# Layer-norm look-ahead statistics in norm_ffn_qkv: per-tile columns replaced by one fixed set of small buffers reused by every group

A Trainium2 kernel in raw Bass, reviewed for correctness before it was run.

## The reference

~~~python
import numpy as np
import jax
import jax.numpy as jnp
def _softmax(x, axis=-1):
    return jax.nn.softmax(x, axis=axis)
def _gelu(x):
    return jax.nn.gelu(x, approximate=True)
def _silu(x):
    return jax.nn.silu(x)
def _sigmoid(x):
    return jax.nn.sigmoid(x)
def _layernorm(x, axis=-1, eps=1e-05):
    m = jnp.mean(x, axis=axis, keepdims=True)
    v = jnp.var(x, axis=axis, keepdims=True)
    return (x - m) / jnp.sqrt(v + eps)
def _scatter_add(tgt, idx, src, axis=0):
    return tgt.at[idx].add(src)
def _segment_sum(src, seg, n):
    return jax.ops.segment_sum(src, seg, n)
kernel_name = 'mk_prb_d1_jaxref_r4_0e6463'
def setup_inputs(seed: int=0):
    np.random.seed(seed)
    _w = jnp.asarray
    def _L0_attn_setup():
        import jax, jax.numpy as jnp
        import numpy as np
        EMBED_DIM = 256
        NUM_HEADS = 16
        HEAD_DIM = EMBED_DIM // NUM_HEADS
        ROPE_BASE = 10000.0
        def _rope(t):
            hd = t.shape[-1]
            half = hd // 2
            S = t.shape[2]
            inv_freq = 1.0 / ROPE_BASE ** (jnp.arange(half, dtype=jnp.float32) / half)
            ang = jnp.arange(S, dtype=jnp.float32)[:, None] * inv_freq[None, :]
            cos, sin = (jnp.cos(ang), jnp.sin(ang))
            t1, t2 = (t[..., :half], t[..., half:])
            return jnp.concatenate([t1 * cos - t2 * sin, t1 * sin + t2 * cos], axis=-1)
        def _attention_mc(x, Wq, Wk, Wv, Wo):
            B, S, D = x.shape
            H, hd = (NUM_HEADS, HEAD_DIM)
            q = (x @ Wq.T).reshape(B, S, H, hd).transpose(0, 2, 1, 3)
            k = (x @ Wk.T).reshape(B, S, H, hd).transpose(0, 2, 1, 3)
            v = (x @ Wv.T).reshape(B, S, H, hd).transpose(0, 2, 1, 3)
            q = _rope(q)
            k = _rope(k)
            scale = 1.0 / jnp.sqrt(jnp.float32(hd))
            scores = jnp.einsum('bhqd,bhkd->bhqk', q, k) * scale
            causal = jnp.tril(jnp.ones((S, S), dtype=bool))
            scores = jnp.where(causal, scores, jnp.finfo(scores.dtype).min)
            attn = jax.nn.softmax(scores, axis=-1)
            out = jnp.einsum('bhqk,bhkd->bhqd', attn, v)
            out = out.transpose(0, 2, 1, 3).reshape(B, S, D)
            return out @ Wo.T
        key = jax.random.key(seed)
        ks = jax.random.split(key, 5)
        B, S, D = (2, 512, EMBED_DIM)
        bound = 1.0 / np.sqrt(D)
        x = jax.random.normal(ks[0], (B, S, D), dtype=jnp.float32)
        Wq = jax.random.uniform(ks[1], (D, D), dtype=jnp.float32, minval=-bound, maxval=bound)
        Wk = jax.random.uniform(ks[2], (D, D), dtype=jnp.float32, minval=-bound, maxval=bound)
        Wv = jax.random.uniform(ks[3], (D, D), dtype=jnp.float32, minval=-bound, maxval=bound)
        Wo = jax.random.uniform(ks[4], (D, D), dtype=jnp.float32, minval=-bound, maxval=bound)
        return {'x': x, 'Wq': Wq, 'Wk': Wk, 'Wv': Wv, 'Wo': Wo}
    _L0_attn_in = _L0_attn_setup()
    def _L0_ffn_setup():
        import jax, jax.numpy as jnp
        import numpy as np
        BLOCK = 16
        _GRID = jnp.array([0.0, 0.5, 1.0, 1.5, 2.0, 3.0, 4.0, 6.0], dtype=jnp.float32)
        _MID = jnp.array([0.25, 0.75, 1.25, 1.75, 2.5, 3.5, 5.0], dtype=jnp.float32)
        def fp4_quant_dequant(x):
            shape = x.shape
            xb = x.reshape(shape[:-1] + (shape[-1] // BLOCK, BLOCK))
            scale = jnp.max(jnp.abs(xb), axis=-1, keepdims=True) / 6.0
            scale = jnp.maximum(scale, jnp.float32(1e-12))
            xn = xb / scale
            idx = jnp.searchsorted(_MID, jnp.abs(xn))
            q = _GRID[idx] * jnp.sign(xn) * scale
            return q.reshape(shape)
        def fp4_linear(x, w):
            xq = fp4_quant_dequant(x)
            wq = fp4_quant_dequant(w)
            return jnp.einsum('bsk,nk->bsn', xq, wq)
        key = jax.random.key(seed)
        k1, k2, k3, k4 = jax.random.split(key, 4)
        H, I = (256, 704)
        x = jax.random.normal(k1, (4, 1024, H), dtype=jnp.float32)
        w_gate = jax.random.normal(k2, (I, H), dtype=jnp.float32) * 0.02
        w_up = jax.random.normal(k3, (I, H), dtype=jnp.float32) * 0.02
        w_down = jax.random.normal(k4, (H, I), dtype=jnp.float32) * 0.02
        return {'x': x, 'w_gate': w_gate, 'w_up': w_up, 'w_down': w_down}
    _L0_ffn_in = _L0_ffn_setup()
    _d = {'L0_attn_x': _L0_attn_in['x'], 'L0_attn_Wq': _L0_attn_in['Wq'], 'L0_attn_Wk': _L0_attn_in['Wk'], 'L0_attn_Wv': _L0_attn_in['Wv'], 'L0_attn_Wo': _L0_attn_in['Wo'], 'L0_ffn_w_gate': _L0_ffn_in['w_gate'], 'L0_ffn_w_up': _L0_ffn_in['w_up'], 'L0_ffn_w_down': _L0_ffn_in['w_down']}
    _x0 = _d['L0_attn_x']
    _d['L0_attn_x'] = jax.random.normal(jax.random.fold_in(jax.random.key(seed), 1), (4, 2048, 256), dtype=_x0.dtype)
    del _x0
    return _d
def reference(L0_attn_x, L0_attn_Wq, L0_attn_Wk, L0_attn_Wv, L0_attn_Wo, L0_ffn_w_gate, L0_ffn_w_up, L0_ffn_w_down):
    def _L0_attn_ref(x, Wq, Wk, Wv, Wo):
        import jax, jax.numpy as jnp
        import numpy as np
        EMBED_DIM = 256
        NUM_HEADS = 16
        HEAD_DIM = EMBED_DIM // NUM_HEADS
        ROPE_BASE = 10000.0
        def _rope(t):
            hd = t.shape[-1]
            half = hd // 2
            S = t.shape[2]
            inv_freq = 1.0 / ROPE_BASE ** (jnp.arange(half, dtype=jnp.float32) / half)
            ang = jnp.arange(S, dtype=jnp.float32)[:, None] * inv_freq[None, :]
            cos, sin = (jnp.cos(ang), jnp.sin(ang))
            t1, t2 = (t[..., :half], t[..., half:])
            return jnp.concatenate([t1 * cos - t2 * sin, t1 * sin + t2 * cos], axis=-1)
        def _attention_mc(x, Wq, Wk, Wv, Wo):
            B, S, D = x.shape
            H, hd = (NUM_HEADS, HEAD_DIM)
            q = (x @ Wq.T).reshape(B, S, H, hd).transpose(0, 2, 1, 3)
            k = (x @ Wk.T).reshape(B, S, H, hd).transpose(0, 2, 1, 3)
            v = (x @ Wv.T).reshape(B, S, H, hd).transpose(0, 2, 1, 3)
            q = _rope(q)
            k = _rope(k)
            scale = 1.0 / jnp.sqrt(jnp.float32(hd))
            scores = jnp.einsum('bhqd,bhkd->bhqk', q, k) * scale
            causal = jnp.tril(jnp.ones((S, S), dtype=bool))
            scores = jnp.where(causal, scores, jnp.finfo(scores.dtype).min)
            attn = jax.nn.softmax(scores, axis=-1)
            out = jnp.einsum('bhqk,bhkd->bhqd', attn, v)
            out = out.transpose(0, 2, 1, 3).reshape(B, S, D)
            return out @ Wo.T
        return _attention_mc(x, Wq, Wk, Wv, Wo)
    def _L0_ffn_ref(x, w_gate, w_up, w_down):
        import jax, jax.numpy as jnp
        import numpy as np
        BLOCK = 16
        _GRID = jnp.array([0.0, 0.5, 1.0, 1.5, 2.0, 3.0, 4.0, 6.0], dtype=jnp.float32)
        _MID = jnp.array([0.25, 0.75, 1.25, 1.75, 2.5, 3.5, 5.0], dtype=jnp.float32)
        def fp4_quant_dequant(x):
            shape = x.shape
            xb = x.reshape(shape[:-1] + (shape[-1] // BLOCK, BLOCK))
            scale = jnp.max(jnp.abs(xb), axis=-1, keepdims=True) / 6.0
            scale = jnp.maximum(scale, jnp.float32(1e-12))
            xn = xb / scale
            idx = jnp.searchsorted(_MID, jnp.abs(xn))
            q = _GRID[idx] * jnp.sign(xn) * scale
            return q.reshape(shape)
        def fp4_linear(x, w):
            xq = fp4_quant_dequant(x)
            wq = fp4_quant_dequant(w)
            return jnp.einsum('bsk,nk->bsn', xq, wq)
        gate = fp4_linear(x, w_gate)
        y = fp4_linear(x, w_up)
        h = jax.nn.silu(gate) * y
        return fp4_linear(h, w_down)
    x = L0_attn_x
    xn = _layernorm(x, axis=-1)
    x = x + _L0_attn_ref(xn, L0_attn_Wq, L0_attn_Wk, L0_attn_Wv, L0_attn_Wo) + _L0_ffn_ref(xn, L0_ffn_w_gate, L0_ffn_w_up, L0_ffn_w_down)
    return x
_drawn_inputs = setup_inputs
def setup_inputs(seed=0):
    import zlib
    import numpy as np
    out = dict(_drawn_inputs(seed))
    spreads = {}
    factors = {'L0_attn_Wq': 7.254, 'L0_attn_Wk': 6.983}
    for name, (base, spread) in spreads.items():
        noise = np.random.default_rng([zlib.crc32(name.encode()), seed]).standard_normal(out[name].shape)
        drawn = base * np.exp(spread * noise) if base else spread * noise
        out[name] = jnp.asarray(drawn.astype(out[name].dtype))
    for name, factor in factors.items():
        out[name] = (out[name] * factor).astype(out[name].dtype)
    return out
~~~

## The kernel before

This version passed the check below.

Parts that the change does not touch are left out, as marked.

~~~python
from contextlib import ExitStack
import numpy as np
import concourse.bass as bass
from concourse import mybir
from concourse.bass import ds
ALU = mybir.AluOpType
ACT = mybir.ActivationFunctionType
F32 = mybir.dt.float32
I32 = mybir.dt.int32
BF16 = mybir.dt.bfloat16
AX = mybir.AxisListType
P = 128
BATCH, SEQ, DIM, HEADS, INNER = 4, 2048, 256, 16, 704
HEAD = DIM // HEADS
KT = DIM // P
GROUP = 512
GT = GROUP // P
TILES = BATCH * SEQ // P
GROUPS = BATCH * SEQ // GROUP
HG = 4
HGS = HEADS // HG
GU = 2 * INNER
IT = -(-INNER // P)
FP4_BLOCK = 16
FP4_DOWN = 1.0 - 2.0 ** -21
LN_EPS = 1e-5
MASK = -3.0e38
PARTS = 3
TERMS = PARTS * (PARTS + 1) // 2
ROWS = TERMS * HEAD
ROWS_M = ROWS + PARTS
VW = 2 * HEAD
QB = SEQ // GROUP
KB = SEQ // P
ITERS = HGS * BATCH
LEAD = 0.52
ONE_PAIR = float(np.array([0x3F803F80], np.uint32).view(np.float32)[0])
WEIGH_AT, WEIGH_STEPS = 3, 2
ORDER = ("stssttsststtssttsstsssstsststsststsssrtststststststostssstststssttststststsststssttsstststssstss"
# ... lines 40 to 56 left out
MAGIC = 2.0 ** 22
def fp4_scaled(nc, link, src, amax, nscale, inv, scaled, between=None):
# ... lines 59 to 61 left out
    if between is not None:
        between()
    link(nc.vector.tensor_scalar(nscale, amax, -1.0 / 6.0, -1e-12, ALU.mult, ALU.min))
    link(nc.vector.reciprocal(inv, nscale))
    return nc.vector.scalar_tensor_tensor(out=scaled.rearrange("p (n b) -> p n b", b=FP4_BLOCK), in0=blocks,
                                          scalar=-FP4_DOWN, in1=inv.unsqueeze(2).broadcast_to(shape),
                                          op0=ALU.mult, op1=ALU.mult)
def fp4_rounded(nc, link, scaled, magic, nscale, out, between=None):
    shape = [out.shape[0], out.shape[1] // FP4_BLOCK, FP4_BLOCK]
    link(nc.vector.scalar_tensor_tensor(out=scaled, in0=magic, scalar=1.25 * MAGIC, in1=scaled,
                                        op0=ALU.max, op1=ALU.add))
    link(nc.vector.scalar_tensor_tensor(out=scaled, in0=magic, scalar=1.25 * MAGIC, in1=scaled,
                                        op0=ALU.max, op1=ALU.subtract))
    if between is not None:
        between()
    return nc.vector.tensor_tensor(out.rearrange("p (n b) -> p n b", b=FP4_BLOCK),
                                   scaled.rearrange("p (n b) -> p n b", b=FP4_BLOCK),
                                   nscale.unsqueeze(2).broadcast_to(shape), ALU.mult)
FP4_LINKS = 5
def norm_ffn_qkv(nc, d, x_all, woT, identf):
    with ExitStack() as ctx:
        def sb(name, shape, dtype=F32):
            return ctx.enter_context(nc.sbuf_tensor(name, shape, dtype))
        def sem(name):
            return ctx.enter_context(nc.semaphore(name))
        gu = ctx.enter_context(nc.psum_tensor("gu", [P, 2, 3 * 512], F32))
        misc = ctx.enter_context(nc.psum_tensor("misc", [P, 2, 512], F32))
        wqkvT = sb("wqkvT_sb", [P, KT, 3 * DIM])
        wguT = sb("wguT", [P, KT, GU])
        wdT = sb("wdT", [P, IT, DIM])
        stats = sb("stats", [P, TILES, 6])
        mean = sb("mean", [P, TILES])
        std = sb("std", [P, TILES])
        var = sb("var", [P, TILES])
        rstd = sb("rstd", [P, TILES])
        nmr = sb("nmr", [P, TILES])
        xn = sb("xn", [P, GT, DIM])
        xq = sb("xq", [P, GT, DIM])
        xT = sb("xT", [P, 2 * KT, GROUP])
        silu = sb("silu", [P, 2, INNER])
        hid = sb("hid", [P, INNER])
        hq = sb("hq", [P, 2, IT * P])
        hT = sb("hT", [P, 2, IT, P])
        amax = sb("amax", [P, 6 * DIM // FP4_BLOCK])
        scale = sb("scale", [P, 6 * DIM // FP4_BLOCK])
        inv = sb("inv", [P, 6 * DIM // FP4_BLOCK])
        nscale = sb("nscale", [P, 2, INNER // FP4_BLOCK])
        scaled = sb("scaled", [P, 2, INNER])
        magic = sb("magic", [P, 2, INNER])
        raw = sb("raw", [P, 4, GROUP])
        turned = sb("turned", [P, 4, GROUP])
        cs = sb("cs", [P, 2, GROUP])
        parts = sb("parts", [P, PARTS, 4, GROUP], BF16)
        vt = sb("vt", [P, HGS, GT, HG, VW])
        wd_raw = sb("wd_raw", [P, KT, INNER])
# ... lines 117 to 133 left out
        next_stats = sem("next_stats")
        next_var = sem("next_var")
        next_std = sem("next_std")
        next_recip = sem("next_recip")
        next_ln = sem("next_ln")
        pool_link = sem("pool_link")
        pool_passed = sem("pool_passed1")
        xn_ready = sem("xn_ready")
        scaled_ready = sem("scaled_ready")
        magic_ready = sem("magic_ready")
# ... lines 144 to 163 left out
        GU_ROWS = slice(0, 5), slice(5, GU // P)
        HALF, HALVES = GT // 2, 2
        QUANTISED = GT + HALVES
        ahead = [("x", 0), ("x", 1)] + [("qk", f) for f in range(4)]
        lead = [(*job, 0) for job in ahead] + [("v", 0, 0), ("xq", 0, 0), ("xq", 1, 0)] + [("wd", i, 0) for i in (0, 2, 4, 5)]
        BEFORE_XQ = lead.index(("xq", 0, 0))
# ... lines 170 to 179 left out
        LEAD = len(lead)
        job_no = {None: numbered(lead), True: numbered(jobs(True)), False: numbered(jobs(False))}
        BANK_JOBS = len(job_no[True]) // 2
# ... lines 183 to 192 left out
        hT_flat = hT[:].rearrange("p a b c -> p (a b c)")
        weights = [(gate_rows[0], flat[0], hT_flat, flat[2]), (gate_rows[1], flat[1], flat[3], scale[:]),
                   (wd_raw[:].rearrange("p k i -> p (k i)"), flat[0], hT_flat, flat[2])]
        def wait_full(eng, g, more, job):
# ... lines 197 to 201 left out
        def wait_last_taken(eng, g, more, jobs):
            last = {job_no[more][job] % 2: job for job in sorted(jobs, key=lambda job: job_no[more][job])}
            for job in last.values():
                wait_taken(eng, g, more, job)
        @block.sync
        def _(sp):
            xr = d["x"].rearrange("(t p) k -> p t k", p=P)
            wr = d["w_gu"].rearrange("(r p) k -> p r k", p=P)
            sp.dma_start(x_all[:, 0:GT, :], xr[:, 0:GT, :]).then_inc(x_first, 16)
            for n, rows in enumerate(GU_ROWS):
                sp.dma_start(wgu_raw[:, rows, :], wr[:, rows, :]).then_inc(gu_loaded[n], 16)
            sp.dma_start(wd_raw[:], d["w_down"].rearrange("(r p) k -> p r k", p=P)).then_inc(w_loaded, 16)
            def angles(g):
                sp.dma_start(cs[:, 0, :], d["cos"][:, ds(g * GROUP, GROUP)]).then_inc(cs_loaded, 16)
                sp.dma_start(cs[:, 1, :], d["sin"][:, ds(g * GROUP, GROUP)]).then_inc(cs_loaded, 16)
            def store_part(g, p):
                for f in range(4):
                    first = HEAD // 2 * (f % 2)
                    place = (PARTS - 1 - p if f // 2 else p) * HEAD + first
                    dst = d["qkp"][f // 2, :, ds(g, 1), place:place + HEAD // 2].rearrange(
                        "h g e a c -> h (g e a) c")
                    sp.dma_start(dst, parts[:, p, f, :]).then_inc(parts_stored, 16)
            def group(g, more):
# ... lines 225 to 229 left out
                for t in range(1, GT):
                    wait_taken(sp, g, more, ("v", t, 0))
                    sp.sem_inc(sp_passed, 1)
                sp.dma_start(d["vscr"][:, ds(g, 1)].rearrange("h g p c -> p (h g) c"),
                             vt[:].rearrange("p h t a b -> p h (t a b)")).then_inc(v_stored, 16)
                await_on(sp, sp_passed, part2_ready, g + 1)
# ... lines 236 to 239 left out
            for g in range(1, GROUPS):
                sp.dma_start(x_all[:, g * GT:(g + 1) * GT, :], xr[:, g * GT:(g + 1) * GT, :]).then_inc(x_loaded, 16)
            sp.dma_start(woT[:], d["woT"].rearrange("(t p) n -> p t n", p=P)).then_inc(wo_loaded, 16)
            with sp.Fori(0, GROUPS - 1) as g:
# ... lines 244 to 249 left out
        def _(pe):
# ... lines 251 to 254 left out
            def job(g, more, kind, t, ahead):
# ... lines 256 to 269 left out
                if kind == "x":
                    pe.wait_ge(xn_ready, group * GT + HALF * (t + 1))
                elif kind == "xq":
                    pe.wait_ge(xq_ready, group * 2 + t + 1)
# ... lines 274 to 309 left out
            pe.wait_ge(qkv_loaded, 2 * 16)
            for kind, t, ahead in lead[:BEFORE_XQ]:
                job(None, None, kind, t, ahead)
            pe.wait_ge(w_quantised, 2)
            for k in range(KT):
                turn_gate(k)
            for kind, t, ahead in lead[BEFORE_XQ:]:
                job(None, None, kind, t, ahead)
            pe.wait_ge(w_taken, KT)
            pe.wait_ge(pads_set, 2)
            wait_taken(pe, None, None, ("xq", 0, 0))
            with pe.Fori(0, GROUPS - 1) as g:
                for kind, t, ahead in jobs(True):
                    job(g, True, kind, t, ahead)
            for kind, t, ahead in jobs(False):
                job(GROUPS - 1, False, kind, t, ahead)
        @block.scalar
        def _(act):
            def norm(g, t):
                nc.scalar.activation(xn[:, t, :], x_all[:, ds(g * GT + t, 1), :].rearrange("p a b -> p (a b)"),
                                     ACT.Identity, scale=rstd[:, ds(g * GT + t, 1)],
                                     bias=nmr[:, ds(g * GT + t, 1)]).then_inc(xn_ready, 1)
            def deviation(tiles, done):
                act.wait_ge(var_ready, done)
                nc.scalar.activation(std[:, tiles], var[:, tiles], ACT.Sqrt).then_inc(std_ready, 1)
            act.dma_start(identf[:], d["identf"]).then_inc(qkv_loaded, 16)
            act.dma_start(wqkvT[:], d["wqkvT"].rearrange("(t p) n -> p t n", p=P)).then_inc(qkv_loaded, 16)
            deviation(slice(0, GT), 1)
            act.wait_ge(ln_ready, 1)
            for t in range(GT):
                norm(0, t)
            def weight_magnitude(n):
                piece, room, magic_room, _ = weights[n]
                w = piece.shape[1]
                act.wait_ge(w_scaled, n + 1)
                nc.scalar.activation(magic_room[:, 0:w], room[:, 0:w], ACT.Abs, scale=MAGIC).then_inc(w_magic, 1)
            def take_gate(k):
                act.wait_ge(w_turned, k + 1)
                nc.scalar.copy(wguT[:, k, :], gu[:, k, 0:GU]).then_inc(w_taken, 1)
            def take(g, more, kind, t, ahead):
                group = ahead if g is None else g + ahead
                bank = misc[:, bank_use(g, more, (kind, t, ahead))[0], :]
                wait_full(act, g, more, (kind, t, ahead))
                if kind in ("x", "xq"):
                    k0 = 0 if kind == "x" else KT
                    dst = xT[:, k0:k0 + KT, t * HALF * P:(t + 1) * HALF * P]
                    src = bank.rearrange("p (k c) -> p k c", c=HALF * P)
                elif kind == "qk":
                    if t == 0:
# ... lines 359 to 376 left out
            def magnitude(n, par, w):
                act.wait_ge(scaled_ready, n + 1)
                nc.scalar.activation(magic[:, par, 0:w], scaled[:, par, 0:w], ACT.Abs, scale=MAGIC).then_inc(magic_ready, 1)
            def group(g, more):
                def taken(kind, *tiles, ahead=0):
                    for t in tiles:
                        if more or not ahead:
                            take(g, more, kind, t, ahead)
                def norms(*tiles):
                    for u in tiles:
                        if more:
                            norm(g + 1, u)
                def gate(t):
                    act.wait_ge(gu_full, g * GT + t + 1)
                    nc.scalar.activation(silu[:, t % 2, :], gu[:, t % 2, 0:INNER], ACT.Silu).then_inc(silu_ready, 1)
                def magnitude_h(t):
                    magnitude(g * QUANTISED + HALVES + t, t % 2, INNER)
                def magnitude_x(half):
                    if more:
                        magnitude(g * QUANTISED + HALVES + GT + half, half, HALF * DIM)
                if more:
                    act.wait_ge(next_var, g + 1)
                    nc.scalar.activation(std[:, ds((g + 1) * GT, GT)], var[:, ds((g + 1) * GT, GT)], ACT.Sqrt
                                         ).then_inc(next_std, 1)
                gate(0)
                if more:
                    act.wait_ge(next_ln, g + 1)
                norms(0, 1, 2)
                taken("v", 1)
                magnitude_h(0)
                gate(1)
                gate(2)
                taken("h0", 0)
                taken("h1", 0)
                magnitude_h(1)
                act.wait_ge(rope_ready, g + 2)
                act.wait_ge(parts_stored, g * (PARTS * 4 * 16) + 1)
                nc.scalar.copy(parts[:, 0, :, :], raw[:]).then_inc(part1_ready, 1)
                gate(3)
                magnitude_h(2)
                taken("v", 2)
                norms(3)
# ... lines 419 to 449 left out
            take_gate(0)
            magnitude(1, 1, HALF * DIM)
            take_gate(1)
            lead_taken(("xq", 0), ("xq", 1))
            weight_magnitude(2)
            lead_taken(("wd", 0), ("wd", 2), ("wd", 4), ("wd", 5))
            with act.Fori(0, GROUPS - 1) as g:
                group(g, True)
            group(GROUPS - 1, False)
        @block.gpsimd
        def _(pool):
            nc.gpsimd.memset(vt[:], 1.0).then_inc(vt_set, 1)
            for s, n in ((bank_free[0], 1), (bank_free[1], 1), (gu_free, 2), (turned_ready, 1), (rope_ready, 1),
                         (rest_ready, 1), (part3_ready, 1), (parts_stored, 1), (v_stored, 1)):
                pool.sem_inc(s, n)
            POOL_LINKS = 11
            def variance_and_scale(j):
                done = [j * POOL_LINKS]
                at = ds((j + 1) * GT, GT)
                even, odd = stats[:, at, 0:3], stats[:, at, 3:6]
                m, sd, v, r, n = (a[:, at] for a in (mean, std, var, rstd, nmr))
                def linked(ins):
                    done[0] = done[0] + 1
                    ins.then_inc(pool_link, 1)
                    await_on(pool, pool_passed, pool_link, done[0])
                await_on(pool, pool_passed, next_stats, j + 1)
                linked(nc.gpsimd.tensor_tensor(m, even[:, :, 1], odd[:, :, 1], ALU.add))
                linked(nc.gpsimd.tensor_tensor(n, even[:, :, 1], odd[:, :, 1], ALU.subtract))
                linked(nc.gpsimd.tensor_tensor(v, even[:, :, 2], odd[:, :, 2], ALU.add))
                linked(nc.gpsimd.tensor_tensor(n, n, n, ALU.mult))
                linked(nc.gpsimd.tensor_scalar(n, n, 0.25, LN_EPS, ALU.mult, ALU.add))
                linked(nc.gpsimd.tensor_scalar(v, v, 1.0 / DIM, None, ALU.mult))
                linked(nc.gpsimd.tensor_scalar(m, m, -0.5, None, ALU.mult))
                nc.gpsimd.tensor_tensor(v, v, n, ALU.add).then_inc(next_var, 1)
                await_on(pool, pool_passed, next_recip, j + 1)
                linked(nc.gpsimd.tensor_tensor(n, r, r, ALU.mult))
                linked(nc.gpsimd.tensor_tensor(n, n, v, ALU.mult))
                linked(nc.gpsimd.tensor_scalar(n, n, -0.5, 1.5, ALU.mult, ALU.add))
                linked(nc.gpsimd.tensor_tensor(r, r, n, ALU.mult))
                nc.gpsimd.tensor_tensor(n, m, r, ALU.mult).then_inc(next_ln, 1)
            with pool.Fori(0, GROUPS - 1) as j:
                variance_and_scale(j)
        @block.vector
        def _(dve):
            link = Chain(dve, dve_chain)
            nc.vector.memset(hq[:, :, INNER:IT * P], 0.0).then_inc(pads_set, 1)
            def scale_w(n):
                piece, room, _, scales = weights[n]
                w = piece.shape[1]
                b = w // FP4_BLOCK
                fp4_scaled(nc, link, piece, amax[:, 0:b], scales[:, 0:b], inv[:, 0:b], room[:, 0:w]).then_inc(w_scaled, 1)
            def round_w(n):
                piece, room, magic_room, scales = weights[n]
                w = piece.shape[1]
                dve.wait_ge(w_magic, n + 1)
                fp4_rounded(nc, link, room[:, 0:w], magic_room[:, 0:w], scales[:, 0:w // FP4_BLOCK], piece
                            ).then_inc(w_quantised, 1)
                dve.wait_ge(w_quantised, n + 1)
            def statistics(tiles):
                for t in tiles:
                    last = nc.vector.bn_stats(stats[:, t, :], x_all[:, t, :])
                link(last)
            def next_statistics(g):
                for t in range(GT):
                    at = ds(g * GT + t, 1)
                    last = nc.vector.bn_stats(stats[:, at, :].rearrange("p a b -> p (a b)"),
                                              x_all[:, at, :].rearrange("p a b -> p (a b)"))
                last.then_inc(next_stats, 1)
            def variances(tiles):
                at = slice(tiles.start, tiles.stop)
                even, odd = stats[:, at, 0:3], stats[:, at, 3:6]
                m, sd, v, r, n = (a[:, at] for a in (mean, std, var, rstd, nmr))
                nc.vector.tensor_tensor(m, even[:, :, 1], odd[:, :, 1], ALU.add)
                nc.vector.tensor_tensor(sd, even[:, :, 1], odd[:, :, 1], ALU.subtract)
                link(nc.vector.tensor_tensor(v, even[:, :, 2], odd[:, :, 2], ALU.add))
                nc.vector.tensor_scalar(m, m, 0.5, None, ALU.mult)
                nc.vector.tensor_scalar(v, v, 1.0 / DIM, LN_EPS, ALU.mult, ALU.add)
                link(nc.vector.scalar_tensor_tensor(out=sd, in0=sd, scalar=0.25, in1=sd, op0=ALU.mult, op1=ALU.mult))
                nc.vector.tensor_tensor(v, v, sd, ALU.add).then_inc(var_ready, 1)
            def reciprocals(tiles, done):
                m, sd, v, r, n = (a[:, tiles.start:tiles.stop] for a in (mean, std, var, rstd, nmr))
                dve.wait_ge(std_ready, done)
                link(nc.vector.reciprocal(r, sd))
                link(nc.vector.tensor_tensor(n, r, r, ALU.mult))
                link(nc.vector.tensor_tensor(n, n, v, ALU.mult))
                link(nc.vector.tensor_scalar(n, n, -0.5, 1.5, ALU.mult, ALU.add))
                link(nc.vector.tensor_tensor(r, r, n, ALU.mult))
                nc.vector.scalar_tensor_tensor(out=n, in0=m, scalar=-1.0, in1=r, op0=ALU.mult,
                                               op1=ALU.mult).then_inc(ln_ready, 1)
            def scaled_to(n, par, src, between=None):
                w = src.shape[1]
# ... lines 541 to 550 left out
            def scale_x(g, n, half, between=None):
                dve.wait_ge(xn_ready, g * GT + HALF * (half + 1))
                scaled_to(n, half, halves_of(xn, half), between)
            def round_x(n, half, before=None):
# ... lines 555 to 557 left out
            LOW, HIGH = slice(0, 4, 2), slice(1, 4, 2)
            def spread(c, n):
                return cs[:, c, :].unsqueeze(1).broadcast_to([P, n, GROUP])
            def rope_products(g, more):
# ... lines 562 to 564 left out
                dve.wait_ge(cs_loaded, g * 32 + 32)
                nc.vector.tensor_tensor(turned[:, LOW, :], raw[:, HIGH, :], spread(1, 2), ALU.mult)
                link(nc.vector.tensor_tensor(turned[:, HIGH, :], raw[:, LOW, :], spread(1, 2), ALU.mult))
                nc.vector.tensor_tensor(raw[:], raw[:], spread(0, 4), ALU.mult).then_inc(turned_ready, 1)
            def rope_sums(g):
                dve.wait_ge(turned_ready, g + 2)
                nc.vector.tensor_tensor(raw[:, LOW, :], raw[:, LOW, :], turned[:, LOW, :], ALU.subtract)
                nc.vector.tensor_tensor(raw[:, HIGH, :], raw[:, HIGH, :], turned[:, HIGH, :],
                                        ALU.add).then_inc(rope_ready, 1)
            def second_rest(g):
                dve.wait_ge(part1_ready, g + 1)
                nc.vector.tensor_tensor(turned[:], raw[:], parts[:, 0, :, :], ALU.subtract).then_inc(rest_ready, 1)
            def third_part(g):
                dve.wait_ge(part2_ready, g + 1)
                nc.vector.tensor_tensor(parts[:, 2, :, :], turned[:], parts[:, 1, :, :],
                                        ALU.subtract).then_inc(part3_ready, 1)
            def scale_h(g, t):
                n = g * QUANTISED + HALVES + t
                dve.wait_ge(silu_ready, g * GT + t + 1)
                dve.wait_ge(scaled_ready, n)
                nc.vector.tensor_tensor(hid[:], silu[:, t % 2, :], gu[:, t % 2, INNER:GU], ALU.mult).then_inc(gu_free, 1)
                dve.wait_ge(gu_free, g * GT + t + 3)
                scaled_to(n, t % 2, hid[:])
# ... lines 588 to 591 left out
            def add_down(g, more, t):
                b, _ = bank_use(g, more, ("down", t, 0))
                wait_full(dve, g, more, ("down", t, 0))
                xt = x_all[:, ds(g * GT + t, 1), :].rearrange("p a b -> p (a b)")
                nc.vector.tensor_tensor(xt, misc[:, b, 0:DIM], xt, ALU.add).then_inc(bank_free[b], 1)
            dve.wait_ge(x_first, 16)
            statistics(range(0, GT))
# ... lines 599 to 607 left out
            scale_x(0, 0, 0)
            scale_x(0, 1, 1)
            round_x(0, 0)
            round_x(1, 1)
            dve.wait_ge(w_loaded, 16)
            dve.wait_ge(xq_ready, 2)
            scale_w(2)
            dve.wait_ge(x_loaded, (GROUPS - 1) * 16)
            next_statistics(1)
            round_w(2)
            rope_products(0, None)
            first = link.n
            per_group = FP4_LINKS * (GT + 2) + 1
            def group(g, more, further):
                link.enter(g * per_group + first)
                ahead = g * QUANTISED + HALVES + GT
                rope_sums(g)
                if further:
                    next_statistics(g + 2)
                if more:
                    at = ds((g + 1) * GT, GT)
                    dve.wait_ge(next_std, g + 1)
                    nc.vector.reciprocal(rstd[:, at], std[:, at]).then_inc(next_recip, 1)
                scale_h(g, 0)
                round_h(g, more, 0)
                scale_h(g, 1)
                scale_h(g, 2)
                round_h(g, more, 1)
                round_h(g, more, 2, lambda: add_down(g, more, 0))
                scale_h(g, 3)
                second_rest(g)
                add_down(g, more, 1)
                if more:
                    scale_x(g + 1, ahead, 0)
                round_h(g, more, 3)
                if more:
                    round_x(ahead, 0, g)
                    scale_x(g + 1, ahead + 1, 1, lambda: add_down(g, more, 2))
                else:
                    add_down(g, more, 2)
                third_part(g)
# ... lines 649 to 657 left out
def attention_plan():
# ... lines 659 to 686 left out
    scores += [("weigh", m, *steps[m]) for m in range(n + 1 - WEIGH_STEPS, n + 1)]
    plan, rows, outs, scored, at = [], [], 0, 0, 0
    for letter in ORDER:
        if letter == "s":
# ... lines 691 to 697 left out
        else:
            plan.append(events[at])
            at += 1
            if at < len(events) and events[at][0] == "top":
                rows.append(("row", *events[at][1:]))
                plan.append(events[at])
                at += 1
    assert scored == len(scores) and at == len(events) and outs == QB and not rows
    for qb in range(QB):
        start = next(n for n, e in enumerate(plan) if e[0] == "scores" and e[3] == qb)
# ... lines 708 to 712 left out
def slot_free(it, n, per_iteration, slots):
    if n >= slots:
        return it * per_iteration + n + 1
    last = max(m for m in range(per_iteration - slots, per_iteration) if m % slots == n)
    return it * per_iteration + last - per_iteration + 1 + slots
SUM_ROWS, SPLIT, LAST = QB * HEADS, (BATCH - 2) * QB, (BATCH - 1) * QB
def load_sums(sp, d, dst, b, loaded):
# ... lines 720 to 735 left out
def split_recips(pool, nc, links, base, rest, parts):
    nc.gpsimd.tensor_copy(parts[0], rest).then_inc(links, 1)
    pool.wait_ge(links, base + 1)
    nc.gpsimd.tensor_tensor(rest, rest, parts[0], ALU.subtract).then_inc(links, 1)
    pool.wait_ge(links, base + 2)
    nc.gpsimd.tensor_copy(parts[1], rest).then_inc(links, 1)
    pool.wait_ge(links, base + 3)
    return nc.gpsimd.tensor_tensor(parts[2], rest, parts[1], ALU.subtract)
def attention(nc, d, identf, qs0, ks0, ahead, sums, pickb, recips):
    plan, STEPS = attention_plan()
    HEAD_STEPS = HG * STEPS
    SCORE_SLOTS, TILE_SLOTS, PROB_STEPS = 3, 4, 2 * WEIGH_STEPS
    PROB_SLOTS = PROB_STEPS * HG
    ROW_COLS, ROW_LANDS = HG * PARTS * GT, HG * 16
    ahead_places = {e: n for n, e in enumerate(e for e in plan if e[0] in ("tile", "row") and e[-1])}
    places = {more: ring_places(plan, more) for more in (True, False)}
    AHEAD_USES, USES = len(ahead_places), len(places[True])
# ... lines 753 to 762 left out
    with ExitStack() as ctx:
        def sb(name, shape, dtype=F32):
            return ctx.enter_context(nc.sbuf_tensor(name, shape, dtype))
        def sem(name):
            return ctx.enter_context(nc.semaphore(name))
        score = ctx.enter_context(nc.psum_tensor("score", [P, SCORE_SLOTS, GROUP], F32))
        acc = ctx.enter_context(nc.psum_tensor("acc", [P, GROUP], F32))
        tile = ctx.enter_context(nc.psum_tensor("tile", [P, TILE_SLOTS, GROUP], F32))
# ... lines 771 to 816 left out
        def _(sp):
            def stack(buf, which, it, c, loaded):
                src = d["qkp"][which].rearrange("h g e a c -> (h g) e a c")[ds(it * QB + c, 1)].rearrange(
                    "a e h c -> (a e) h c")
                row = 0
# ... lines 822 to 826 left out
            def v_load(par, it):
                src = d["vscr"].rearrange("h g p c -> (h g) p c")[ds(it * QB, QB)]
                sp.dma_start(vs[par][:].rearrange("p g t h e -> p g (t h e)"),
                             src.rearrange("g p c -> p g c")).then_inc(v_loaded[par], 16)
# ... lines 831 to 836 left out
            def store(it, e):
                qb = e[1]
                await_on(sp, sp_passed, acc_taken, it * QB + qb + 2)
                dst = d["oscr"].rearrange("h g p c -> (h g) p c")[ds(it * QB + qb, 1)]
                sp.dma_start(dst.rearrange("a p c -> (a p) c"), acc_sb[:, qb % 2, :]).then_inc(out_stored[qb % 2], 16)
            def place_row(it, par, more, e):
# ... lines 843 to 862 left out
            def iteration(it, par, more):
                last = QB - 1
                for e in plan:
                    if e[0] == "row" and (more or not e[-1]):
                        place_row(it, (par + e[-1]) % 2, more, e)
                        if more is False and e[1] == last - 1:
                            for stored in out_stored:
                                await_on(sp, sp_passed, stored, it * (QB // 2 * 16) + 1)
# ... lines 871 to 873 left out
                    elif e[0] == "out":
                        if more is False and e[1] == last:
                            keep_recips()
                        store(it, e)
# ... lines 878 to 902 left out
        def _(pe):
# ... lines 904 to 907 left out
            def max_tile(it, more, i, par, e):
# ... lines 909 to 918 left out
                mm.then_inc(tile_full, 1)
            def max_row(it, more, at, e):
                if it is None:
                    pe.wait_ge(identb_ready, 2)
                pe.wait_ge(top_ready, at * QB + e[1] + 1)
                bank = tile_slot(it, more, e)
                nc.tensor.matmul(bank[:, 0:P], top_parts[:, e[1], :], identb[:],
# ... lines 926 to 978 left out
        def _(act):
# ... lines 980 to 986 left out
            def exponentials(it, e):
# ... lines 988 to 992 left out
                nc.scalar.activation(prob[:, k % PROB_SLOTS, 0:width], score[:, k % SCORE_SLOTS, 0:width],
                                     ACT.Exp, scale=HEAD ** -0.5).then_inc(probs_ready, 1)
            def take_acc(it, e):
                act.wait_ge(pv_done, it * STEPS + e[1] + 1 + PROB_STEPS)
# ... lines 997 to 1008 left out
        def _(pool):
# ... lines 1010 to 1016 left out
            TOP_LINKS = 3
            def split_maxima(number, qb):
# ... lines 1019 to 1021 left out
                await_on(pool, pool_passed, topm_ready, number + 1)
                nc.gpsimd.tensor_copy(part[:, :, :, 0], m).then_inc(pool_links, 1)
                await_on(pool, pool_passed, pool_links, done + 1)
                nc.gpsimd.tensor_tensor(r, m, part[:, :, :, 0], ALU.subtract).then_inc(pool_links, 1)
                await_on(pool, pool_passed, pool_links, done + 2)
                nc.gpsimd.tensor_copy(part[:, :, :, 1], r).then_inc(pool_links, 1)
                await_on(pool, pool_passed, pool_links, done + 3)
                nc.gpsimd.tensor_tensor(part[:, :, :, 2], r, part[:, :, :, 1], ALU.subtract).then_inc(top_ready, 1)
            def iteration(it, more):
                for e in plan:
# ... lines 1032 to 1043 left out
        def _(dve):
# ... lines 1045 to 1050 left out
            def reduce_tile(it, more, e):
# ... lines 1052 to 1057 left out
                for h in range(heads):
                    head = bank[:, h * width:(h + 1) * width]
                    last = nc.vector.tensor_tensor_reduce(
                        out=head, in0=head, in1=mask[:, GROUP - width:GROUP],
                        scale=1.0, scalar=MASK, op0=ALU.add, op1=ALU.max, accum_out=top[:, j, h0 + h, c:c + 1])
                last.then_inc(tile_taken, 1)
            def maxima(it, more, number, qb):
                n, _ = place(it, more, last_tile[qb])
# ... lines 1066 to 1093 left out
            dve.wait_ge(sums_loaded, (BATCH - 1) * QB * 16)
            nc.vector.reciprocal(sums, sums).then_inc(recips_ready, 1)
def out_projection(nc, d, x_all, woT, ahead, pickb, recips, out):
    FIRST = len(ahead)
    Y_SLOTS = 4
    with ExitStack() as ctx:
        def sb(name, shape, dtype=F32):
            return ctx.enter_context(nc.sbuf_tensor(name, shape, dtype))
        def sem(name):
            return ctx.enter_context(nc.semaphore(name))
        spread = ctx.enter_context(nc.psum_tensor("o_spread", [P, 2, KT, GROUP], F32))
        prod = ctx.enter_context(nc.psum_tensor("o_prod", [P, GT, 512], F32))
# ... lines 1106 to 1179 left out
        def _(dve):
            def scale(g):
                if g >= FIRST:
                    dve.wait_ge(att_loaded[g - FIRST], HGS * 16)
                if g >= 2:
                    dve.wait_ge(prod_full, (g - 1) * GT)
                for k in range(KT):
                    dve.wait_ge(spread_full, g * KT + k + 1)
                    nc.vector.tensor_tensor(scaledT[g % 2][:, k, :], attT[g][:, k, :], spread[:, g % 2, k, :],
                                            ALU.mult).then_inc(scaled_ready, 1)
            scale(0)
            scale(1)
            for g in range(GROUPS):
                if g >= Y_SLOTS:
                    dve.wait_ge(y_stored[g % Y_SLOTS], g // Y_SLOTS * 16)
                for t in range(GT):
                    dve.wait_ge(prod_full, g * GT + t + 1)
                    nc.vector.tensor_tensor(y[g % Y_SLOTS][:, t, :], prod[:, t, 0:DIM], x_all[:, g * GT + t, :],
                                            ALU.add).then_inc(prod_taken, 1)
                if g + 2 < GROUPS:
                    scale(g + 2)
                if g < GT:
                    if not g:
                        dve.wait_ge(sums_loaded, QB * 16)
                    piece = sums[:, g * P:(g + 1) * P]
                    nc.vector.reciprocal(piece, piece).then_inc(recips_ready, 1)
def program(nc, d, out):
    d["qkp"] = nc.dram_tensor("qkp", [2, HGS, GROUPS, PARTS * HEAD, HG, GROUP], BF16).ap()
    d["vscr"] = nc.dram_tensor("vscr", [HGS, GROUPS, P, GT * HG * VW], F32).ap()
    d["oscr"] = nc.dram_tensor("oscr", [HGS, GROUPS, P, GROUP], F32).ap()
    d["rscr"] = nc.dram_tensor("rscr", [PARTS, BATCH, QB, HEADS, GROUP], BF16).ap()
    with nc.sbuf_tensor("x_all", [P, TILES, DIM], F32) as x_all, nc.sbuf_tensor("woT_sb", [P, KT, DIM], F32) as woT, \
            nc.sbuf_tensor("identf_sb", [P, P], F32) as identf:
        norm_ffn_qkv(nc, d, x_all, woT, identf)
        with nc.sbuf_tensor("qs0", [P, HG, SEQ], BF16) as qs0, nc.sbuf_tensor("ks0", [P, HG, SEQ], BF16) as ks0, \
                nc.sbuf_tensor("pickb", [PARTS * HEADS, DIM], BF16) as pickb, \
                nc.sbuf_tensor("recips", [PARTS * HEADS, SPLIT, GROUP], BF16) as recips:
# ... lines 1217 to 1222 left out
def constants():
# ... lines 1224 to 1234 left out
    return {"spread": spread, "cos": np.tile(cos, (1, BATCH)), "sin": np.tile(sin, (1, BATCH)).astype(np.float32), "mask": mask,
# ... lines 1236 to 1239 left out
def kernel(L0_attn_x, L0_attn_Wq, L0_attn_Wk, L0_attn_Wv, L0_attn_Wo, L0_ffn_w_gate, L0_ffn_w_up, L0_ffn_w_down):
# ... lines 1241 to 1252 left out
    d = {k: nc.dram_tensor(f"in_{k}", v.shape, mybir.dt.from_np(v.dtype), kind="ExternalInput").ap()
         for k, v in a.items()}
    out = nc.dram_tensor("out", (BATCH * SEQ, DIM), F32, kind="ExternalOutput").ap()
# ... lines 1256 to 1259 left out
~~~

## The change

The look-ahead layer norm of group g+1 used to index `stats`, `mean`, `var`, `std`, `rstd` and `nmr` with a loop register. The change gives it one fixed set of buffers (`stats1`, `mean1`, `var1`, `std1`, `square1`, `rstd1`, `nmr1`), so VectorE, GpSimd and ScalarE use static addresses inside their loops. A separate `square1` takes over the scratch role of `nmr`, so that scale and bias stay intact until ScalarE has normalised the group. A wait on `next_var` in VectorE keeps `stats1` until GpSimd has consumed it. Group 0 keeps the old buffers.

~~~diff
--- before.py
+++ after.py
@@ -94,8 +94,11 @@
         std = sb("std", [P, TILES])
         var = sb("var", [P, TILES])
         rstd = sb("rstd", [P, TILES])
         nmr = sb("nmr", [P, TILES])
+        stats1 = sb("stats1", [P, GT, 6])
+        mean1, var1, std1, square1, rstd1, nmr1 = (sb(name, [P, GT]) for name in
+                                                   ("mean1", "var1", "std1", "square1", "rstd1", "nmr1"))
         xn = sb("xn", [P, GT, DIM])
         xq = sb("xq", [P, GT, DIM])
         xT = sb("xT", [P, 2 * KT, GROUP])
         silu = sb("silu", [P, 2, INNER])
@@ -324,21 +327,20 @@
             for kind, t, ahead in jobs(False):
                 job(GROUPS - 1, False, kind, t, ahead)
         @block.scalar
         def _(act):
-            def norm(g, t):
+            def norm(g, t, scales=rstd1, biases=nmr1):
                 nc.scalar.activation(xn[:, t, :], x_all[:, ds(g * GT + t, 1), :].rearrange("p a b -> p (a b)"),
-                                     ACT.Identity, scale=rstd[:, ds(g * GT + t, 1)],
-                                     bias=nmr[:, ds(g * GT + t, 1)]).then_inc(xn_ready, 1)
+                                     ACT.Identity, scale=scales[:, t:t + 1], bias=biases[:, t:t + 1]).then_inc(xn_ready, 1)
             def deviation(tiles, done):
                 act.wait_ge(var_ready, done)
                 nc.scalar.activation(std[:, tiles], var[:, tiles], ACT.Sqrt).then_inc(std_ready, 1)
             act.dma_start(identf[:], d["identf"]).then_inc(qkv_loaded, 16)
             act.dma_start(wqkvT[:], d["wqkvT"].rearrange("(t p) n -> p t n", p=P)).then_inc(qkv_loaded, 16)
             deviation(slice(0, GT), 1)
             act.wait_ge(ln_ready, 1)
             for t in range(GT):
-                norm(0, t)
+                norm(0, t, rstd, nmr)
             def weight_magnitude(n):
                 piece, room, magic_room, _ = weights[n]
                 w = piece.shape[1]
                 act.wait_ge(w_scaled, n + 1)
@@ -395,10 +397,9 @@
                     if more:
                         magnitude(g * QUANTISED + HALVES + GT + half, half, HALF * DIM)
                 if more:
                     act.wait_ge(next_var, g + 1)
-                    nc.scalar.activation(std[:, ds((g + 1) * GT, GT)], var[:, ds((g + 1) * GT, GT)], ACT.Sqrt
-                                         ).then_inc(next_std, 1)
+                    nc.scalar.activation(std1[:], var1[:], ACT.Sqrt).then_inc(next_std, 1)
                 gate(0)
                 if more:
                     act.wait_ge(next_ln, g + 1)
                 norms(0, 1, 2)
@@ -464,29 +465,28 @@
                 pool.sem_inc(s, n)
             POOL_LINKS = 11
             def variance_and_scale(j):
                 done = [j * POOL_LINKS]
-                at = ds((j + 1) * GT, GT)
-                even, odd = stats[:, at, 0:3], stats[:, at, 3:6]
-                m, sd, v, r, n = (a[:, at] for a in (mean, std, var, rstd, nmr))
+                even, odd = stats1[:, :, 0:3], stats1[:, :, 3:6]
+                m, v, q, r, n = (a[:] for a in (mean1, var1, square1, rstd1, nmr1))
                 def linked(ins):
                     done[0] = done[0] + 1
                     ins.then_inc(pool_link, 1)
                     await_on(pool, pool_passed, pool_link, done[0])
                 await_on(pool, pool_passed, next_stats, j + 1)
                 linked(nc.gpsimd.tensor_tensor(m, even[:, :, 1], odd[:, :, 1], ALU.add))
-                linked(nc.gpsimd.tensor_tensor(n, even[:, :, 1], odd[:, :, 1], ALU.subtract))
+                linked(nc.gpsimd.tensor_tensor(q, even[:, :, 1], odd[:, :, 1], ALU.subtract))
                 linked(nc.gpsimd.tensor_tensor(v, even[:, :, 2], odd[:, :, 2], ALU.add))
-                linked(nc.gpsimd.tensor_tensor(n, n, n, ALU.mult))
-                linked(nc.gpsimd.tensor_scalar(n, n, 0.25, LN_EPS, ALU.mult, ALU.add))
+                linked(nc.gpsimd.tensor_tensor(q, q, q, ALU.mult))
+                linked(nc.gpsimd.tensor_scalar(q, q, 0.25, LN_EPS, ALU.mult, ALU.add))
                 linked(nc.gpsimd.tensor_scalar(v, v, 1.0 / DIM, None, ALU.mult))
                 linked(nc.gpsimd.tensor_scalar(m, m, -0.5, None, ALU.mult))
-                nc.gpsimd.tensor_tensor(v, v, n, ALU.add).then_inc(next_var, 1)
+                nc.gpsimd.tensor_tensor(v, v, q, ALU.add).then_inc(next_var, 1)
                 await_on(pool, pool_passed, next_recip, j + 1)
-                linked(nc.gpsimd.tensor_tensor(n, r, r, ALU.mult))
-                linked(nc.gpsimd.tensor_tensor(n, n, v, ALU.mult))
-                linked(nc.gpsimd.tensor_scalar(n, n, -0.5, 1.5, ALU.mult, ALU.add))
-                linked(nc.gpsimd.tensor_tensor(r, r, n, ALU.mult))
+                linked(nc.gpsimd.tensor_tensor(q, r, r, ALU.mult))
+                linked(nc.gpsimd.tensor_tensor(q, q, v, ALU.mult))
+                linked(nc.gpsimd.tensor_scalar(q, q, -0.5, 1.5, ALU.mult, ALU.add))
+                linked(nc.gpsimd.tensor_tensor(r, r, q, ALU.mult))
                 nc.gpsimd.tensor_tensor(n, m, r, ALU.mult).then_inc(next_ln, 1)
             with pool.Fori(0, GROUPS - 1) as j:
                 variance_and_scale(j)
         @block.vector
@@ -510,11 +510,10 @@
                     last = nc.vector.bn_stats(stats[:, t, :], x_all[:, t, :])
                 link(last)
             def next_statistics(g):
                 for t in range(GT):
-                    at = ds(g * GT + t, 1)
-                    last = nc.vector.bn_stats(stats[:, at, :].rearrange("p a b -> p (a b)"),
-                                              x_all[:, at, :].rearrange("p a b -> p (a b)"))
+                    last = nc.vector.bn_stats(stats1[:, t, :],
+                                              x_all[:, ds(g * GT + t, 1), :].rearrange("p a b -> p (a b)"))
                 last.then_inc(next_stats, 1)
             def variances(tiles):
                 at = slice(tiles.start, tiles.stop)
                 even, odd = stats[:, at, 0:3], stats[:, at, 3:6]
@@ -622,13 +621,13 @@
                 link.enter(g * per_group + first)
                 ahead = g * QUANTISED + HALVES + GT
                 rope_sums(g)
                 if further:
+                    dve.wait_ge(next_var, g + 1)
                     next_statistics(g + 2)
                 if more:
-                    at = ds((g + 1) * GT, GT)
                     dve.wait_ge(next_std, g + 1)
-                    nc.vector.reciprocal(rstd[:, at], std[:, at]).then_inc(next_recip, 1)
+                    nc.vector.reciprocal(rstd1[:], std1[:]).then_inc(next_recip, 1)
                 scale_h(g, 0)
                 round_h(g, more, 0)
                 scale_h(g, 1)
                 scale_h(g, 2)
~~~

## The check

The check is the build for the chip, then a run in the instruction-level simulator with its race detector on. The run must end, and the outputs must be finite and agree with the reference within bounds. The ways it can end:

A. it passes
B. a data race: two accesses to the same memory (SBUF, PSUM or DRAM) that nothing orders, a PSUM bank conflict among them
C. a semaphore race: a wait that different increments can meet, or an increment or clear that is not ordered with a wait and can change what the wait sees
D. deadlock or hang: instructions wait on each other for ever, whether the build finds the cycle, the simulator stops, or the run times out
E. NaN or inf turns up in an output or on the way
F. wrong values: finite, but they differ from the reference by more than the check allows
G. a read of memory that was never written or still holds another tile's data, or an access out of bounds
H. the build refuses the kernel: no space, an operand or instruction that the hardware rules do not allow, or a check of the builder such as low-precision accumulation
I. the chip stops the program with an error

## The review, before the run

Each value that had its own columns per group now shares one buffer across 15 trips. The question for each buffer is what orders its rewrite after the last read of the trip before.

**`stats1`.** VectorE writes it and GpSimd reads it in three linked instructions. The rewrite follows `dve.wait_ge(next_var, g + 1)`, and `next_var` rises only after those links. Safe.

**`var1`.** ScalarE's Sqrt reads it, and GpSimd reads it in the linked `q, q, v`. GpSimd passes `next_recip >= j+1` before trip j+1. That follows VectorE's wait on `next_std`, hence the Sqrt. Safe.

**`std1`.** ScalarE rewrites it after `next_var >= g+2`. GpSimd reaches that only after `next_recip >= g+1`, which signals the end of VectorE's read. Safe.

**`rstd1`.** VectorE rewrites it after `next_std >= g+2`. ScalarE raises that after `norms(3)` of group g in its own order, and after it waited for `next_ln >= g+1`. This covers both the `norm` reads and GpSimd's last read of `r`. Safe.

**`nmr1`.** It is now written only by the final multiply, after `next_recip`, which by the same chain follows the previous group's norms. Safe.

**`square1`.** Its last reader, `r, r, q`, is linked. Safe.

**`mean1`.** This deserves the least trust. Trip j ends with `nc.gpsimd.tensor_tensor(n, m, r, ALU.mult).then_inc(next_ln, 1)`, which reads `m` and is not `linked`. Trip j+1 opens with `await_on(pool, pool_passed, next_stats, j + 1)`, then `linked(nc.gpsimd.tensor_tensor(m, even[:, :, 1], odd[:, :, 1], ALU.add))`, which overwrites `m`.

- For j=0 the second trip needs `next_stats >= 2`. VectorE raises it in `next_statistics(2)`, which stands before `reciprocal(rstd1[:], std1[:])` in group 0.
- The final multiply of trip 0 needs `next_recip >= 1`, which comes from that later reciprocal. So `next_stats >= 2` says nothing about the multiply.
- The last link awaited in trip 0 is number 11, on `r, r, q`, one instruction before the multiply. GpSimd never waits for `next_ln`.
- Only program order separates this read from the write. Before the change the two trips used different columns, so the missing wait was harmless.

Whether program order is enough is the doubtful point. The same lanes are involved, so the values would probably survive on the chip. The Trainium skill, "GPSIMD Engine Reference", says completion gates only those that wait on the semaphore and does not hold back the next Pool instruction.

The passing code treats such reuse as needing a wait:
- `rope_products` links the second `turned` product before overwriting `raw`, although the third instruction reads nothing that the second wrote.
- `scale_h` holds `dve.wait_ge(scaled_ready, n)` before it rewrites `hid`.

Both are same-engine write-after-read waits. No unsynchronised case is visible in the old code.

**Counts.** `linked` runs 7 + 4 = 11 times, equal to `POOL_LINKS`. `next_stats` gets 1 + 14 = 15 increments for 15 trips. `next_var`, `next_std`, `next_recip` and `next_ln` each get 15.

**Deadlock.** The new `next_var` wait in group g needs only `next_stats >= g+1`, raised in the lead or in group g-1, and the previous trip's `next_recip`. There is no cycle.

**Shapes and space.** `scales[:, t:t + 1]` is [P, 1], and group 0 passes `rstd, nmr` at columns 0 to 3. `stats1[:, t, :]` is [P, 6]. The additions are 192 bytes per partition. The visible buffers come to roughly 200 KB against 208 KiB.

**Numerics and unwritten reads.** The arithmetic is unchanged, and every new buffer is written before it is read.

The likeliest failure is a reported write-after-read race on `mean1` between consecutive GpSimd trips.

A 0.35, B 0.57, C 0.02, D 0.02, E 0.005, F 0.01, G 0.005, H 0.015, I 0.005

Forecast: B

## The result

The version failed with a data race.

~~~text
RaceCondition: Single-core race (core 0)
WRITE(mean1) without proper synchronization with prior op READ(mean1) which is Pool instruction #19, but this WRITE is only synchronized with Pool instructions through #18.
Prior Instruction I-979 :  PL TensorTensor out=[dt.float32@nmr1_set:[[4, 128], [1, 4]]] in=[dt.float32@mean1_set:[[4, 128], [1, 4]], dt.float32@rstd1_set:[[4, 128], [1, 4]]] op=AluOpType.mult  update:S[next_ln]++1
Current Instruction I-919 :  PL TensorTensor out=[dt.float32@mean1_set:[[4, 128], [1, 4]]] in=[dt.float32@stats1_set+1:[[24, 128], [6, 4]], dt.float32@stats1_set+4:[[24, 128], [6, 4]]] op=AluOpType.add  update:S[pool_link]++1
~~~

## The repair

A later version passed the same check. Against the failing version:

~~~diff
--- before.py
+++ after.py
@@ -481,18 +481,19 @@
                 linked(nc.gpsimd.tensor_scalar(v, v, 1.0 / DIM, None, ALU.mult))
                 linked(nc.gpsimd.tensor_scalar(m, m, -0.5, None, ALU.mult))
                 nc.gpsimd.tensor_tensor(v, v, q, ALU.add).then_inc(next_var, 1)
                 await_on(pool, pool_passed, next_recip, j + 1)
                 linked(nc.gpsimd.tensor_tensor(q, r, r, ALU.mult))
                 linked(nc.gpsimd.tensor_tensor(q, q, v, ALU.mult))
                 linked(nc.gpsimd.tensor_scalar(q, q, -0.5, 1.5, ALU.mult, ALU.add))
                 linked(nc.gpsimd.tensor_tensor(r, r, q, ALU.mult))
                 nc.gpsimd.tensor_tensor(n, m, r, ALU.mult).then_inc(next_ln, 1)
+                await_on(pool, pool_passed, next_ln, j + 1)
             with pool.Fori(0, GROUPS - 1) as j:
                 variance_and_scale(j)
         @block.vector
         def _(dve):
             link = Chain(dve, dve_chain)
             nc.vector.memset(hq[:, :, INNER:IT * P], 0.0).then_inc(pads_set, 1)
             def scale_w(n):
                 piece, room, _, scales = weights[n]
                 w = piece.shape[1]
~~~

## Why

The fault lies in `variance_and_scale(j)`, across the boundary between two GpSimd trips. A trip ends with `nc.gpsimd.tensor_tensor(n, m, r, ALU.mult).then_inc(next_ln, 1)`, which reads `mean1` through `m`. The following trip's first arithmetic is `linked(nc.gpsimd.tensor_tensor(m, even[:, :, 1], odd[:, :, 1], ALU.add))`, which overwrites `mean1`.

Before the change, `m` was a slice at `ds((j + 1) * GT, GT)`, so consecutive trips touched different columns. The change makes every trip use the same four columns.

The order is easiest to follow from trip 0 to trip 1:

- The first `next_stats` increment comes from `next_statistics(1)` before the VectorE loop.
- The second comes from `next_statistics(2)` in group 0, once `dve.wait_ge(next_var, g + 1)` passes with value 1.
- Only after that, in VectorE's code, does the reciprocal raise `next_recip` to 1.
- Trip 0's last multiply needs that `next_recip`. Trip 1's write needs `next_stats >= 2`, which was raised earlier and therefore proves nothing about the multiply.

GpSimd's own waits do not cover it either. The last link of a trip is on `r, r, q`, the instruction just before the multiply. The multiply raises `next_ln`, and in this version only ScalarE is shown waiting on `next_ln`.

The message agrees. It names a read of `mean1_set` that updates `S[next_ln]++1` as Pool instruction #19, and says the write is ordered only through #18. The write takes `stats1_set+1` and `stats1_set+4` and updates `S[pool_link]++1`, which matches the first add of a trip. The checker does not accept program order on one engine as an ordering here.

The repair is one line, `await_on(pool, pool_passed, next_ln, j + 1)`, after the multiply. `next_ln` rises once per trip, and only through that multiply, so the value `j + 1` proves that this trip's multiply has completed. The next trip's write of `mean1` then comes after the read. This is a real ordering and does not merely hide the report.

The wait cannot hang, because the multiply it waits for has already been issued; it holds GpSimd only until that multiply completes. It adds nothing to `pool_link`, so the count of 11 in `POOL_LINKS` stands.

The rest of the change stays as it was in the version that passed: `square1`, the new `next_var` wait in VectorE, the static scale and bias operands and the other fixed buffers. None of them needed repair for this check.

The message does not say which trip the reported pair belongs to. Nor does anything shown settle whether a second mean buffer, alternated by trip, would also have passed (not run).

## On a chip

Probably only the checker objects. The Trainium skill, "GPSIMD Engine Reference", says each core serves its own 16 partitions and starts the next instruction once its share of the current one is finished, and both instructions cover the same 128 partitions from the same start, so each core would read `mean1` before overwriting it. The page's measured hazard is a read of partitions that another core wrote, which this is not; no chip run is shown.

## The review in hindsight

The review was right and named the exact pair of instructions. The deciding step was to test whether trip 1's entry condition implies that trip 0's multiply is done: "`next_stats >= 2` says nothing about the multiply". It then closed the other route by noting that the last awaited link, number 11, sits "one instruction before the multiply". The message's #18 and #19 match that gap of one.

The open point was whether same-engine program order would satisfy the checker. The review judged it from the passing code, where `rope_products` and `scale_h` hold waits for same-engine write-after-read, and still left 0.35 on a pass. That was sound evidence, though not proof.

Its clearances of `stats1`, `var1`, `std1`, `rstd1`, `nmr1` and `square1` agree with the later run, since the repaired version passed with nothing changed but the added wait.

## What to carry to other kernels

When buffers indexed by the loop trip become one fixed set, pair the last reader of each buffer on every engine that reads it in one trip with the first writer in the next, including pairs on the same engine. For each pair, find a wait whose value can be reached only after that reader completes, or, for a pair on the same engine, an explicit drain between the two. The last instruction of a loop body is the one to check first: if it signals only another engine, the issuing engine has no proof of its completion until it passes a wait whose value can be reached only after that instruction completes, or an explicit drain, and here this check did not take program order in its place.
